# DLRM tower: five embedding tables looked up by one-hot matmul, interaction rows packed by triples, PSUM banks of the MLP shared

A Trainium2 kernel in raw Bass, reviewed for correctness before it was run.

## The reference

~~~python
import numpy as np
import jax
import jax.numpy as jnp
def _softmax(x, axis=-1):
    return jax.nn.softmax(x, axis=axis)
def _gelu(x):
    return jax.nn.gelu(x, approximate=True)
def _silu(x):
    return jax.nn.silu(x)
def _sigmoid(x):
    return jax.nn.sigmoid(x)
def _layernorm(x, axis=-1, eps=1e-05):
    m = jnp.mean(x, axis=axis, keepdims=True)
    v = jnp.var(x, axis=axis, keepdims=True)
    return (x - m) / jnp.sqrt(v + eps)
def _scatter_add(tgt, idx, src, axis=0):
    return tgt.at[idx].add(src)
def _segment_sum(src, seg, n):
    return jax.ops.segment_sum(src, seg, n)
kernel_name = 'mk_dlrm_tower_d1_rec_r8_c88e78'
def setup_inputs(seed: int=0):
    np.random.seed(seed)
    _w = jnp.asarray
    def _rec_inputs():
        import jax
        import jax.numpy as jnp
        _tk = jax.random.key(seed)
        ids = jnp.stack([jax.random.randint(jax.random.fold_in(_tk, 200 + f), (2048,), 0, v, jnp.int32) for f, v in enumerate([1250, 1000, 125000, 1250, 1250, 1250, 12500, 1000, 12500, 12500, 1250, 1000, 12500, 1250, 1250, 1250, 1000, 1250, 1000, 1000, 12500, 1000, 1250, 1000, 1250, 1000])], axis=1)
        tbl_0 = 0.05 * jax.random.normal(jax.random.fold_in(_tk, 500 + 0), (1250, 128), jnp.float32)
        tbl_1 = 0.05 * jax.random.normal(jax.random.fold_in(_tk, 500 + 1), (1000, 128), jnp.float32)
        tbl_2 = 0.05 * jax.random.normal(jax.random.fold_in(_tk, 500 + 2), (125000, 128), jnp.float32)
        tbl_3 = 0.05 * jax.random.normal(jax.random.fold_in(_tk, 500 + 3), (1250, 128), jnp.float32)
        tbl_4 = 0.05 * jax.random.normal(jax.random.fold_in(_tk, 500 + 4), (1250, 128), jnp.float32)
        tbl_5 = 0.05 * jax.random.normal(jax.random.fold_in(_tk, 500 + 5), (1250, 128), jnp.float32)
        tbl_6 = 0.05 * jax.random.normal(jax.random.fold_in(_tk, 500 + 6), (12500, 128), jnp.float32)
        tbl_7 = 0.05 * jax.random.normal(jax.random.fold_in(_tk, 500 + 7), (1000, 128), jnp.float32)
        tbl_8 = 0.05 * jax.random.normal(jax.random.fold_in(_tk, 500 + 8), (12500, 128), jnp.float32)
        tbl_9 = 0.05 * jax.random.normal(jax.random.fold_in(_tk, 500 + 9), (12500, 128), jnp.float32)
        tbl_10 = 0.05 * jax.random.normal(jax.random.fold_in(_tk, 500 + 10), (1250, 128), jnp.float32)
        tbl_11 = 0.05 * jax.random.normal(jax.random.fold_in(_tk, 500 + 11), (1000, 128), jnp.float32)
        tbl_12 = 0.05 * jax.random.normal(jax.random.fold_in(_tk, 500 + 12), (12500, 128), jnp.float32)
        tbl_13 = 0.05 * jax.random.normal(jax.random.fold_in(_tk, 500 + 13), (1250, 128), jnp.float32)
        tbl_14 = 0.05 * jax.random.normal(jax.random.fold_in(_tk, 500 + 14), (1250, 128), jnp.float32)
        tbl_15 = 0.05 * jax.random.normal(jax.random.fold_in(_tk, 500 + 15), (1250, 128), jnp.float32)
        tbl_16 = 0.05 * jax.random.normal(jax.random.fold_in(_tk, 500 + 16), (1000, 128), jnp.float32)
        tbl_17 = 0.05 * jax.random.normal(jax.random.fold_in(_tk, 500 + 17), (1250, 128), jnp.float32)
        tbl_18 = 0.05 * jax.random.normal(jax.random.fold_in(_tk, 500 + 18), (1000, 128), jnp.float32)
        tbl_19 = 0.05 * jax.random.normal(jax.random.fold_in(_tk, 500 + 19), (1000, 128), jnp.float32)
        tbl_20 = 0.05 * jax.random.normal(jax.random.fold_in(_tk, 500 + 20), (12500, 128), jnp.float32)
        tbl_21 = 0.05 * jax.random.normal(jax.random.fold_in(_tk, 500 + 21), (1000, 128), jnp.float32)
        tbl_22 = 0.05 * jax.random.normal(jax.random.fold_in(_tk, 500 + 22), (1250, 128), jnp.float32)
        tbl_23 = 0.05 * jax.random.normal(jax.random.fold_in(_tk, 500 + 23), (1000, 128), jnp.float32)
        tbl_24 = 0.05 * jax.random.normal(jax.random.fold_in(_tk, 500 + 24), (1250, 128), jnp.float32)
        tbl_25 = 0.05 * jax.random.normal(jax.random.fold_in(_tk, 500 + 25), (1000, 128), jnp.float32)
        _rk = jax.random.fold_in(_tk, 7)
        r_bottom_output = -0.000520686 + 1.00062 * jax.random.normal(jax.random.fold_in(_rk, 101), (2048, 128), jnp.float32)
        W_top1 = 0.0456912 * jax.random.normal(jax.random.fold_in(_tk, 801), (479, 512), jnp.float32)
        W_top2 = 0.0441942 * jax.random.normal(jax.random.fold_in(_tk, 802), (512, 256), jnp.float32)
        W_top3 = 0.0625 * jax.random.normal(jax.random.fold_in(_tk, 803), (256, 1), jnp.float32)
        b_top1 = jnp.zeros((512,), jnp.float32)
        b_top2 = jnp.zeros((256,), jnp.float32)
        return (r_bottom_output, ids, tbl_0, tbl_1, tbl_2, tbl_3, tbl_4, tbl_5, tbl_6, tbl_7, tbl_8, tbl_9, tbl_10, tbl_11, tbl_12, tbl_13, tbl_14, tbl_15, tbl_16, tbl_17, tbl_18, tbl_19, tbl_20, tbl_21, tbl_22, tbl_23, tbl_24, tbl_25, W_top1, b_top1, W_top2, b_top2, W_top3)
    r_bottom_output, ids, tbl_0, tbl_1, tbl_2, tbl_3, tbl_4, tbl_5, tbl_6, tbl_7, tbl_8, tbl_9, tbl_10, tbl_11, tbl_12, tbl_13, tbl_14, tbl_15, tbl_16, tbl_17, tbl_18, tbl_19, tbl_20, tbl_21, tbl_22, tbl_23, tbl_24, tbl_25, W_top1, b_top1, W_top2, b_top2, W_top3 = _rec_inputs()
    def _L0_rec_setup():
        import jax, jax.numpy as jnp
        import numpy as np
        NUM_FEATURES = 27
        _TRIU_I, _TRIU_J = np.triu_indices(NUM_FEATURES, k=1)
        key = jax.random.key(seed)
        k1, k2 = jax.random.split(key)
        bottom_output = jax.random.normal(k1, (2048, 128), dtype=jnp.float32)
        embeddings = jax.random.normal(k2, (2048, 26, 128), dtype=jnp.float32)
        return {'bottom_output': bottom_output, 'embeddings': embeddings}
    _L0_rec_all = _L0_rec_setup()
    _L0_rec_in = {k: v for k, v in _L0_rec_all.items() if k in ()}
    del _L0_rec_all
    return {'r_bottom_output': r_bottom_output, 'ids': ids, 'tbl_0': tbl_0, 'tbl_1': tbl_1, 'tbl_2': tbl_2, 'tbl_3': tbl_3, 'tbl_4': tbl_4, 'tbl_5': tbl_5, 'tbl_6': tbl_6, 'tbl_7': tbl_7, 'tbl_8': tbl_8, 'tbl_9': tbl_9, 'tbl_10': tbl_10, 'tbl_11': tbl_11, 'tbl_12': tbl_12, 'tbl_13': tbl_13, 'tbl_14': tbl_14, 'tbl_15': tbl_15, 'tbl_16': tbl_16, 'tbl_17': tbl_17, 'tbl_18': tbl_18, 'tbl_19': tbl_19, 'tbl_20': tbl_20, 'tbl_21': tbl_21, 'tbl_22': tbl_22, 'tbl_23': tbl_23, 'tbl_24': tbl_24, 'tbl_25': tbl_25, 'W_top1': W_top1, 'b_top1': b_top1, 'W_top2': W_top2, 'b_top2': b_top2, 'W_top3': W_top3}
def reference(r_bottom_output, ids, tbl_0, tbl_1, tbl_2, tbl_3, tbl_4, tbl_5, tbl_6, tbl_7, tbl_8, tbl_9, tbl_10, tbl_11, tbl_12, tbl_13, tbl_14, tbl_15, tbl_16, tbl_17, tbl_18, tbl_19, tbl_20, tbl_21, tbl_22, tbl_23, tbl_24, tbl_25, W_top1, b_top1, W_top2, b_top2, W_top3):
    import jax
    import jax.numpy as jnp
    def _L0_rec_ref(bottom_output, embeddings):
        import jax, jax.numpy as jnp
        import numpy as np
        NUM_FEATURES = 27
        _TRIU_I, _TRIU_J = np.triu_indices(NUM_FEATURES, k=1)
        all_emb = jnp.concatenate([bottom_output[:, None, :], embeddings], axis=1)
        gram = jnp.einsum('bfd,bgd->bfg', all_emb, all_emb)
        return gram[:, _TRIU_I, _TRIU_J]
    e = jnp.stack([tbl_0[ids[:, 0]], tbl_1[ids[:, 1]], tbl_2[ids[:, 2]], tbl_3[ids[:, 3]], tbl_4[ids[:, 4]], tbl_5[ids[:, 5]], tbl_6[ids[:, 6]], tbl_7[ids[:, 7]], tbl_8[ids[:, 8]], tbl_9[ids[:, 9]], tbl_10[ids[:, 10]], tbl_11[ids[:, 11]], tbl_12[ids[:, 12]], tbl_13[ids[:, 13]], tbl_14[ids[:, 14]], tbl_15[ids[:, 15]], tbl_16[ids[:, 16]], tbl_17[ids[:, 17]], tbl_18[ids[:, 18]], tbl_19[ids[:, 19]], tbl_20[ids[:, 20]], tbl_21[ids[:, 21]], tbl_22[ids[:, 22]], tbl_23[ids[:, 23]], tbl_24[ids[:, 24]], tbl_25[ids[:, 25]]], axis=1)
    z = _L0_rec_ref(r_bottom_output, e)
    z = z.reshape(z.shape[0], -1)
    h = jnp.concatenate([z, r_bottom_output], axis=1)
    h = jnp.maximum(h @ W_top1 + b_top1, 0.0)
    h = jnp.maximum(h @ W_top2 + b_top2, 0.0)
    y = h @ W_top3
    return y
_drawn_inputs = setup_inputs
def setup_inputs(seed=0):
    import zlib
    import numpy as np
    out = dict(_drawn_inputs(seed))
    spreads = {'b_top1': (0.0, 0.1), 'b_top2': (0.0, 0.1)}
    factors = {}
    for name, (base, spread) in spreads.items():
        noise = np.random.default_rng([zlib.crc32(name.encode()), seed]).standard_normal(out[name].shape)
        drawn = base * np.exp(spread * noise) if base else spread * noise
        out[name] = jnp.asarray(drawn.astype(out[name].dtype))
    for name, factor in factors.items():
        out[name] = (out[name] * factor).astype(out[name].dtype)
    return out
~~~

## The kernel before

This version passed the check below.

~~~python
from contextlib import ExitStack
import numpy as np
import concourse.bass as bass
from concourse import mybir
ACT = mybir.ActivationFunctionType
ALU = mybir.AluOpType
F32 = mybir.dt.float32
I32 = mybir.dt.int32
P = 128
NUM_TABLES = 26
F = NUM_TABLES + 1
GROUP = 4
GROUPS = [list(range(a, min(a + GROUP, F))) for a in range(1, F, GROUP)]
NG = len(GROUPS)
QUAD = 32
NQUAD = P // QUAD
HALVES = 2
PER_QUAD = P // HALVES // NQUAD
PAIR = 2 * P
def pair_rows():
    pieces, row = [], 0
    for f in range(F - 1):
        g = f + 1
        while g < F:
            n = min(F - g, P - row % P)
            pieces.append((f, g, row // P, row % P, n))
            g += n
            row += n
    return pieces, row
PIECES, NPAIRS = pair_rows()
ZCHUNKS = -(-NPAIRS // P)
def tower(nc, bottomT, ids, tables, W1, b1, W2, b2, W3, out):
    B = bottomT.shape[1]
    TILES = B // P
    NPAIR_TILES = B // PAIR
    H1, H2 = W1.shape[1], W2.shape[1]
    M1, M2 = H1 // P, H2 // P
    chunk_rows = [min(P, NPAIRS - P * c) for c in range(ZCHUNKS)] + [P]
    chunk_first = [P * c for c in range(ZCHUNKS)] + [NPAIRS]
    PACKED = 16 * len(PIECES)
    with ExitStack() as ctx:
        def sb(name, shape, dt=F32):
            return ctx.enter_context(nc.sbuf_tensor(name, shape, dt))
        def sem(name):
            return ctx.enter_context(nc.semaphore(name))
        identity = sb("identity", [P, P])
        ids_all = sb("ids_all", [P, TILES + 1, NUM_TABLES], I32)
        ids_now = [sb(f"ids_now{p}", [P, NUM_TABLES], I32) for p in range(2)]
        rows = [sb(f"rows{p}", [P, F, P]) for p in range(2)]
        embT = [sb(f"embT{p}", [P, P, F]) for p in range(2)]
        bottom = sb("bottom", [P, B])
        gram = sb("gram", [F, F, PAIR])
        z = sb("z", [P, ZCHUNKS, PAIR])
        w1 = sb("w1", [P, ZCHUNKS + 1, H1])
        w2 = sb("w2", [P, M1, H2])
        w3 = sb("w3", [P, M2])
        bias1 = sb("bias1", [P, M1])
        bias2 = sb("bias2", [P, M2])
        h1 = sb("h1", [P, M1, PAIR])
        h2 = sb("h2", [P, M2, PAIR])
        y = sb("y", [1, PAIR])
        turned = [ctx.enter_context(nc.psum_tensor(f"turned{b}", [P, GROUP, P], F32)) for b in range(2)]
        gram_ps = [ctx.enter_context(nc.psum_tensor(f"gram_ps{h}", [P, PER_QUAD, F], F32)) for h in range(HALVES)]
        h1_ps = [ctx.enter_context(nc.psum_tensor(f"h1_ps{b}", [P, 512], F32)) for b in range(2)]
        h2_ps = [ctx.enter_context(nc.psum_tensor(f"h2_ps{b}", [P, 512], F32)) for b in range(2)]
        y_ps = h1_ps[0][0:1, 0:PAIR]
        ids_loaded = sem("ids_loaded")
        bottom_loaded = sem("bottom_loaded")
        weights_loaded = sem("weights_loaded")
        identity_zero = sem("identity_zero")
        identity_ready = sem("identity_ready")
        pad_ready = sem("pad_ready")
        ids_staged = sem("ids_staged")
        tile_begun = sem("tile_begun")
        gathered = [[sem(f"gathered{p}_{g}") for g in range(NG)] for p in range(2)]
        group_turned = sem("group_turned")
        group_placed = sem("group_placed")
        bottom_placed = sem("bottom_placed")
        gram_done = sem("gram_done")
        gram_moved = sem("gram_moved")
        z_packed = sem("z_packed")
        h1_done = sem("h1_done")
        h1_ready = sem("h1_ready")
        h2_done = sem("h2_done")
        h2_ready = sem("h2_ready")
        y_done = sem("y_done")
        y_ready = sem("y_ready")
        y_stored = sem("y_stored")
        WEIGHT_LOADS = len(chunk_rows) + 4
        block = ctx.enter_context(nc.Block())
        @block.sync
        def _(sp):
            sp.dma_start(ids_all[:, 0:TILES, :], ids.rearrange("(t p) f -> p t f", p=P)).then_inc(ids_loaded, 16)
            sp.dma_start(bottom[:], bottomT).then_inc(bottom_loaded, 16)
            def pack(i, first):
                if not first:
                    sp.wait_ge(h1_done, M1 * i)
                    sp.wait_ge(ids_loaded, 16)
                sp.wait_ge(gram_moved, 2 * HALVES * (i + 1))
                for f, g, chunk, row, n in PIECES:
                    sp.dma_start(z[row:row + n, chunk, :], gram[g:g + n, f, :]).then_inc(z_packed, 16)
            pack(0, True)
            with sp.Fori(1, NPAIR_TILES) as i:
                pack(i, False)
        @block.gpsimd
        def _(pool):
            pool.memset(identity[:], 0.0).then_inc(identity_zero, 1)
            pool.wait_ge(identity_zero, 1)
            pool.affine_select(out=identity[:], in_=identity[:], compare_op=ALU.not_equal, fill=1.0, base=0,
                               pattern=[[-1, P]], channel_multiplier=1).then_inc(identity_ready, 1)
            def gather(i, p, first):
                if not first:
                    pool.wait_ge(group_turned, NG * (2 * i + p - 1))
                pool.wait_ge(ids_staged, 2 * i + p + 1)
                pool.sem_inc(tile_begun, 1)
                for g, features in enumerate(GROUPS):
                    for f in features:
                        pool.indirect_dma_start(
                            rows[p][:, f, :], None, tables[f - 1],
                            bass.IndirectOffsetOnAxis(ap=ids_now[p][:, f - 1:f], axis=0),
                        ).then_inc(gathered[p][g], 16)
            for p in range(2):
                gather(0, p, True)
            with pool.Fori(1, NPAIR_TILES) as i:
                for p in range(2):
                    gather(i, p, False)
        @block.tensor
        def _(pe):
            def turn(i, p, first):
                for g, features in enumerate(GROUPS):
                    b = (NG * p + g) % 2
                    pe.wait_ge(gathered[p][g], 16 * len(features) * (i + 1))
                    if not (first and NG * p + g < 2):
                        pe.wait_ge(group_placed, NG * (2 * i + p) + g - 1)
                    for k, f in enumerate(features):
                        mm = pe.transpose(turned[b][:, k, :], rows[p][:, f, :], identity[:])
                    mm.then_inc(group_turned, 1)
            def grams(i, p, first):
                pe.wait_ge(group_placed, NG * (2 * i + p + 1))
                pe.wait_ge(bottom_placed, 2 * i + p + 1)
                for h in range(HALVES):
                    if not (first and p == 0):
                        pe.wait_ge(gram_moved, HALVES * (2 * i + p - 1) + h + 1)
                    for q in range(PER_QUAD):
                        for c in range(NQUAD):
                            e = embT[p][:, (h * NQUAD + c) * PER_QUAD + q, :]
                            mm = pe.matmul(gram_ps[h][QUAD * c:QUAD * c + F, q, :], e, e, start=True, stop=True)
                    mm.then_inc(gram_done, 1)
            def mlp(j, first):
                pe.wait_ge(z_packed, PACKED * (j + 1))
                for m in range(M1):
                    if m == 0 and not first:
                        pe.wait_ge(y_ready, j)
                    if m >= 2:
                        pe.wait_ge(h1_ready, M1 * j + m - 1)
                    for k, n in enumerate(chunk_rows):
                        x = z[0:n, k, :] if k < ZCHUNKS else bottom[:, bass.ds(PAIR * j, PAIR)]
                        mm = pe.matmul(h1_ps[m % 2][:, 0:PAIR], w1[0:n, k, P * m:P * m + P], x,
                                       start=(k == 0), stop=(k == ZCHUNKS))
                    mm.then_inc(h1_done, 1)
                for m in range(M2):
                    for k in range(M1):
                        if m == 0:
                            pe.wait_ge(h1_ready, M1 * j + k + 1)
                        mm = pe.matmul(h2_ps[m % 2][:, 0:PAIR], w2[:, k, P * m:P * m + P], h1[:, k, :],
                                       start=(k == 0), stop=(k == M1 - 1))
                    mm.then_inc(h2_done, 1)
                for k in range(M2):
                    pe.wait_ge(h2_ready, M2 * j + k + 1)
                    mm = pe.matmul(y_ps, w3[:, k:k + 1], h2[:, k, :], start=(k == 0), stop=(k == M2 - 1))
                mm.then_inc(y_done, 1)
            pe.wait_ge(identity_ready, 1)
            for p in range(2):
                turn(0, p, True)
                grams(0, p, True)
            pe.wait_ge(weights_loaded, 16 * WEIGHT_LOADS)
            pe.wait_ge(bottom_loaded, 16)
            turn(1, 0, False)
            grams(1, 0, False)
            mlp(0, True)
            turn(1, 1, False)
            grams(1, 1, False)
            with pe.Fori(2, NPAIR_TILES) as i:
                turn(i, 0, False)
                grams(i, 0, False)
                mlp(i - 1, False)
                turn(i, 1, False)
                grams(i, 1, False)
            mlp(NPAIR_TILES - 1, False)
        @block.vector
        def _(dve):
            def stage_ids(t, slot):
                dve.tensor_copy(ids_now[slot][:], ids_all[:, bass.ds(t, 1), :].rearrange("p a f -> p (a f)")).then_inc(ids_staged, 1)
            def place(i, p, first):
                if not first:
                    dve.wait_ge(gram_done, HALVES * (2 * i + p - 1))
                dve.tensor_copy(embT[p][:, :, 0], bottom[:, bass.ds(P * (2 * i + p), P)]).then_inc(bottom_placed, 1)
                for g, features in enumerate(GROUPS):
                    n = len(features)
                    dve.wait_ge(group_turned, NG * (2 * i + p) + g + 1)
                    dve.tensor_copy(embT[p][:, :, features[0]:features[0] + n],
                                    turned[(NG * p + g) % 2][:, 0:n, :].rearrange("p f s -> p s f"),
                                    ).then_inc(group_placed, 1)
            dve.memset(ids_all[:, TILES, :], 0).then_inc(pad_ready, 1)
            dve.wait_ge(ids_loaded, 16)
            stage_ids(0, 0)
            dve.wait_ge(bottom_loaded, 16)
            dve.wait_ge(pad_ready, 1)
            stage_ids(1, 1)
            place(0, 0, True)
            stage_ids(2, 0)
            place(0, 1, True)
            with dve.Fori(1, NPAIR_TILES) as i:
                stage_ids(2 * i + 1, 1)
                place(i, 0, False)
                stage_ids(2 * i + 2, 0)
                place(i, 1, False)
        @block.scalar
        def _(act):
            for k, n in enumerate(chunk_rows):
                act.dma_start(w1[0:n, k, :], W1[chunk_first[k]:chunk_first[k] + n, :]).then_inc(weights_loaded, 16)
            act.dma_start(w2[:], W2.rearrange("(k p) n -> p k n", p=P)).then_inc(weights_loaded, 16)
            for tile, dram in ((w3, W3), (bias1, b1), (bias2, b2)):
                act.dma_start(tile[:], dram).then_inc(weights_loaded, 16)
            def move_gram(i, p, first):
                if p == 0 and not first:
                    act.wait_ge(z_packed, PACKED * i)
                for h in range(HALVES):
                    act.wait_ge(gram_done, HALVES * (2 * i + p) + h + 1)
                    for c in range(NQUAD):
                        s = P * p + (h * NQUAD + c) * PER_QUAD
                        ins = act.copy(gram[:, :, s:s + PER_QUAD],
                                       gram_ps[h][QUAD * c:QUAD * c + F, :, :].rearrange("f s g -> f g s"))
                    ins.then_inc(gram_moved, 1)
            def mlp(j, first):
                for m in range(M1):
                    act.wait_ge(h1_done, M1 * j + m + 1)
                    if m == 0 and not first:
                        act.wait_ge(h2_done, M2 * j)
                    act.activation(h1[:, m, :], h1_ps[m % 2][:, 0:PAIR], ACT.Relu, bias=bias1[:, m:m + 1]).then_inc(h1_ready, 1)
                for m in range(M2):
                    act.wait_ge(h2_done, M2 * j + m + 1)
                    if m == 0 and not first:
                        act.wait_ge(y_done, j)
                    act.activation(h2[:, m, :], h2_ps[m % 2][:, 0:PAIR], ACT.Relu, bias=bias2[:, m:m + 1]).then_inc(h2_ready, 1)
                act.wait_ge(y_done, j + 1)
                if not first:
                    act.wait_ge(y_stored, 16 * j)
                act.copy(y[:], y_ps).then_inc(y_ready, 1)
                act.wait_ge(y_ready, j + 1)
                act.dma_start(out[:, bass.ds(PAIR * j, PAIR)], y[:]).then_inc(y_stored, 16)
            for p in range(2):
                move_gram(0, p, True)
            act.wait_ge(weights_loaded, 16 * WEIGHT_LOADS)
            move_gram(1, 0, False)
            mlp(0, True)
            move_gram(1, 1, False)
            with act.Fori(2, NPAIR_TILES) as i:
                move_gram(i, 0, False)
                mlp(i - 1, False)
                move_gram(i, 1, False)
            mlp(NPAIR_TILES - 1, False)
            act.wait_ge(y_stored, 16 * NPAIR_TILES)
def kernel(**inputs):
    import concourse.bacc as bacc
    from concourse.bass_utils import run_bass_kernel_spmd
    nc = bacc.Bacc("TRN2", target_bir_lowering=False, num_devices=1)
    arrays = {}
    def dram(name, a):
        arrays[name] = np.ascontiguousarray(a)
        return nc.dram_tensor(name, arrays[name].shape, mybir.dt.from_np(arrays[name].dtype), kind="ExternalInput").ap()
    bottomT = dram("bottomT", np.asarray(inputs["r_bottom_output"]).T)
    ids = dram("ids", inputs["ids"])
    tables = [dram(f"tbl_{n}", inputs[f"tbl_{n}"]) for n in range(NUM_TABLES)]
    W1 = dram("W1", inputs["W_top1"])
    b1 = dram("b1", np.asarray(inputs["b_top1"]).reshape(-1, P).T)
    W2 = dram("W2", inputs["W_top2"])
    b2 = dram("b2", np.asarray(inputs["b_top2"]).reshape(-1, P).T)
    W3 = dram("W3", np.asarray(inputs["W_top3"]).reshape(-1, P).T)
    B = arrays["ids"].shape[0]
    out = nc.dram_tensor("out", (1, B), F32, kind="ExternalOutput").ap()
    tower(nc, bottomT, ids, tables, W1, b1, W2, b2, W3, out)
    r = run_bass_kernel_spmd(nc, [arrays], core_ids=[0])
    return np.asarray(r.results[0]["out"]).reshape(B, 1)
~~~

## The change

Five of the 1000-row tables stop going through indirect DMA. Each is held in SBUF as three bf16 parts whose sum restores the fp32 value, and a one-hot matmul selects the rows directly in transposed form.
The feature-pair packing is rewritten so that nine DMAs per pair of tiles move three gram columns each. `w1` is laid out to match, with zeros at duplicate and diagonal rows.
The two MLP layers now share two PSUM banks, which frees two banks for the lookups. `embT` becomes one buffer covering a pair of tiles.

~~~diff
--- before.py
+++ after.py
@@ -4,41 +4,54 @@
 from concourse import mybir
 ACT = mybir.ActivationFunctionType
 ALU = mybir.AluOpType
 F32 = mybir.dt.float32
+BF16 = mybir.dt.bfloat16
 I32 = mybir.dt.int32
 P = 128
 NUM_TABLES = 26
 F = NUM_TABLES + 1
+LOOKED_UP = (17, 20, 22, 24, 26)
+GATHERED = [f for f in range(1, F) if f not in LOOKED_UP]
 GROUP = 4
-GROUPS = [list(range(a, min(a + GROUP, F))) for a in range(1, F, GROUP)]
+PARTS = 3
+def evenly_spaced(features, most):
+    runs = []
+    for f in features:
+        run = runs[-1] if runs else []
+        if run and len(run) < most and (len(run) == 1 or f - run[-1] == run[-1] - run[-2]):
+            run.append(f)
+        else:
+            runs.append([f])
+    return runs
+GROUPS = evenly_spaced(GATHERED, GROUP)
 NG = len(GROUPS)
+NL = len(LOOKED_UP)
 QUAD = 32
 NQUAD = P // QUAD
 HALVES = 2
 PER_QUAD = P // HALVES // NQUAD
 PAIR = 2 * P
-def pair_rows():
-    pieces, row = [], 0
-    for f in range(F - 1):
-        g = f + 1
-        while g < F:
-            n = min(F - g, P - row % P)
-            pieces.append((f, g, row // P, row % P, n))
-            g += n
-            row += n
-    return pieces, row
-PIECES, NPAIRS = pair_rows()
-ZCHUNKS = -(-NPAIRS // P)
-def tower(nc, bottomT, ids, tables, W1, b1, W2, b2, W3, out):
+CHUNKS = 3
+TRIPLES = []
+ZROWS = 0
+for t in range(0, F - 1, CHUNKS):
+    TRIPLES.append((t, t + 1, ZROWS, F - 1 - t))
+    ZROWS += F - 1 - t
+assert ZROWS <= P
+def tower(nc, bottomT, ids, ids_rows, tables, W1, b1, W2, b2, W3, out):
     B = bottomT.shape[1]
     TILES = B // P
     NPAIR_TILES = B // PAIR
     H1, H2 = W1.shape[1], W2.shape[1]
     M1, M2 = H1 // P, H2 // P
-    chunk_rows = [min(P, NPAIRS - P * c) for c in range(ZCHUNKS)] + [P]
-    chunk_first = [P * c for c in range(ZCHUNKS)] + [NPAIRS]
-    PACKED = 16 * len(PIECES)
+    chunk_rows = [ZROWS] * CHUNKS + [P]
+    NPAIRS = F * (F - 1) // 2
+    V = tables[LOOKED_UP[0] - 1].shape[0]
+    VCHUNKS = -(-V // P)
+    VROWS = V // VCHUNKS
+    assert VROWS * VCHUNKS == V and all(tables[f - 1].shape[0] == V for f in LOOKED_UP)
+    PACKED = 16 * len(TRIPLES)
     with ExitStack() as ctx:
         def sb(name, shape, dt=F32):
             return ctx.enter_context(nc.sbuf_tensor(name, shape, dt))
         def sem(name):
@@ -46,13 +59,19 @@
         identity = sb("identity", [P, P])
         ids_all = sb("ids_all", [P, TILES + 1, NUM_TABLES], I32)
         ids_now = [sb(f"ids_now{p}", [P, NUM_TABLES], I32) for p in range(2)]
         rows = [sb(f"rows{p}", [P, F, P]) for p in range(2)]
-        embT = [sb(f"embT{p}", [P, P, F]) for p in range(2)]
+        embT = sb("embT", [P, PAIR, F])
+        row_number_i = sb("row_number_i", [P, VCHUNKS], I32)
+        row_number = sb("row_number", [P, VCHUNKS])
+        ids_wide = sb("ids_wide", [P, NL, B], I32)
+        onehot = [sb(f"onehot{b}", [P, VCHUNKS, PAIR], BF16) for b in range(2)]
+        small = [sb(f"small{b}", [P, VCHUNKS, P]) for b in range(2)]
+        parts = sb("parts", [P, NL, PARTS, VCHUNKS, P], BF16)
         bottom = sb("bottom", [P, B])
         gram = sb("gram", [F, F, PAIR])
-        z = sb("z", [P, ZCHUNKS, PAIR])
-        w1 = sb("w1", [P, ZCHUNKS + 1, H1])
+        z = sb("z", [P, CHUNKS, PAIR])
+        w1 = sb("w1", [P, CHUNKS + 1, H1])
         w2 = sb("w2", [P, M1, H2])
         w3 = sb("w3", [P, M2])
         bias1 = sb("bias1", [P, M1])
         bias2 = sb("bias2", [P, M2])
@@ -60,11 +79,11 @@
         h2 = sb("h2", [P, M2, PAIR])
         y = sb("y", [1, PAIR])
         turned = [ctx.enter_context(nc.psum_tensor(f"turned{b}", [P, GROUP, P], F32)) for b in range(2)]
         gram_ps = [ctx.enter_context(nc.psum_tensor(f"gram_ps{h}", [P, PER_QUAD, F], F32)) for h in range(HALVES)]
-        h1_ps = [ctx.enter_context(nc.psum_tensor(f"h1_ps{b}", [P, 512], F32)) for b in range(2)]
-        h2_ps = [ctx.enter_context(nc.psum_tensor(f"h2_ps{b}", [P, 512], F32)) for b in range(2)]
-        y_ps = h1_ps[0][0:1, 0:PAIR]
+        looked_ps = [ctx.enter_context(nc.psum_tensor(f"looked_ps{b}", [P, 512], F32)) for b in range(2)]
+        mlp_ps = [ctx.enter_context(nc.psum_tensor(f"mlp_ps{b}", [P, 512], F32)) for b in range(2)]
+        y_ps = mlp_ps[0][0:1, 0:PAIR]
         ids_loaded = sem("ids_loaded")
         bottom_loaded = sem("bottom_loaded")
         weights_loaded = sem("weights_loaded")
         identity_zero = sem("identity_zero")
@@ -75,8 +94,17 @@
         gathered = [[sem(f"gathered{p}_{g}") for g in range(NG)] for p in range(2)]
         group_turned = sem("group_turned")
         group_placed = sem("group_placed")
         bottom_placed = sem("bottom_placed")
+        wide_loaded = sem("wide_loaded")
+        numbers_made = sem("numbers_made")
+        numbers_ready = sem("numbers_ready")
+        small_loaded = [sem(f"small_loaded{b}") for b in range(2)]
+        part_done = sem("part_done")
+        onehot_built = sem("onehot_built")
+        looked_up = sem("looked_up")
+        lookup_placed = sem("lookup_placed")
+        w1_zero = sem("w1_zero")
         gram_done = sem("gram_done")
         gram_moved = sem("gram_moved")
         z_packed = sem("z_packed")
         h1_done = sem("h1_done")
@@ -85,21 +113,36 @@
         h2_ready = sem("h2_ready")
         y_done = sem("y_done")
         y_ready = sem("y_ready")
         y_stored = sem("y_stored")
-        WEIGHT_LOADS = len(chunk_rows) + 4
+        WEIGHT_LOADS = F - 1 + 1 + 4
+        PART_STEPS = 2 * PARTS - 1
+        def uses_before(i, n):
+            if n >= 2:
+                return NL * i + n - 1
+            return NL * i - (NL - n) % 2
         block = ctx.enter_context(nc.Block())
         @block.sync
         def _(sp):
             sp.dma_start(ids_all[:, 0:TILES, :], ids.rearrange("(t p) f -> p t f", p=P)).then_inc(ids_loaded, 16)
             sp.dma_start(bottom[:], bottomT).then_inc(bottom_loaded, 16)
+            for n, f in enumerate(LOOKED_UP):
+                sp.dma_start(ids_wide[:, n, :], ids_rows[n:n + 1, :].to_broadcast([P, B])).then_inc(wide_loaded, 16)
+            sp.wait_ge(w1_zero, 1)
+            w1_row = 0
+            for f in range(F - 1):
+                first_f, first_g, row, n = TRIPLES[f // CHUNKS]
+                row += f + 1 - first_g
+                n = F - 1 - f
+                sp.dma_start(w1[row:row + n, f - first_f, :], W1[w1_row:w1_row + n, :]).then_inc(weights_loaded, 16)
+                w1_row += n
+            sp.dma_start(w1[:, CHUNKS, :], W1[NPAIRS:NPAIRS + P, :]).then_inc(weights_loaded, 16)
             def pack(i, first):
                 if not first:
                     sp.wait_ge(h1_done, M1 * i)
-                    sp.wait_ge(ids_loaded, 16)
                 sp.wait_ge(gram_moved, 2 * HALVES * (i + 1))
-                for f, g, chunk, row, n in PIECES:
-                    sp.dma_start(z[row:row + n, chunk, :], gram[g:g + n, f, :]).then_inc(z_packed, 16)
+                for f, g, row, n in TRIPLES:
+                    sp.dma_start(z[row:row + n, :, :], gram[g:g + n, f:f + CHUNKS, :]).then_inc(z_packed, 16)
             pack(0, True)
             with sp.Fori(1, NPAIR_TILES) as i:
                 pack(i, False)
         @block.gpsimd
@@ -107,8 +150,9 @@
             pool.memset(identity[:], 0.0).then_inc(identity_zero, 1)
             pool.wait_ge(identity_zero, 1)
             pool.affine_select(out=identity[:], in_=identity[:], compare_op=ALU.not_equal, fill=1.0, base=0,
                                pattern=[[-1, P]], channel_multiplier=1).then_inc(identity_ready, 1)
+            pool.iota(row_number_i[:], pattern=[[VROWS, VCHUNKS]], base=0, channel_multiplier=1).then_inc(numbers_made, 1)
             def gather(i, p, first):
                 if not first:
                     pool.wait_ge(group_turned, NG * (2 * i + p - 1))
                 pool.wait_ge(ids_staged, 2 * i + p + 1)
@@ -125,8 +169,19 @@
                 for p in range(2):
                     gather(i, p, False)
         @block.tensor
         def _(pe):
+            def look_up(i, first):
+                for n in range(NL):
+                    pe.wait_ge(onehot_built, NL * i + n + 1)
+                    if not (first and n < 2):
+                        pe.wait_ge(lookup_placed, uses_before(i, n))
+                    for c in range(VCHUNKS):
+                        for part in range(PARTS):
+                            mm = pe.matmul(looked_ps[n % 2][:, 0:PAIR], parts[0:VROWS, n, part, c, :],
+                                           onehot[n % 2][0:VROWS, c, :], start=(c == 0 and part == 0),
+                                           stop=(c == VCHUNKS - 1 and part == PARTS - 1))
+                    mm.then_inc(looked_up, 1)
             def turn(i, p, first):
                 for g, features in enumerate(GROUPS):
                     b = (NG * p + g) % 2
                     pe.wait_ge(gathered[p][g], 16 * len(features) * (i + 1))
@@ -136,15 +191,16 @@
                         mm = pe.transpose(turned[b][:, k, :], rows[p][:, f, :], identity[:])
                     mm.then_inc(group_turned, 1)
             def grams(i, p, first):
                 pe.wait_ge(group_placed, NG * (2 * i + p + 1))
-                pe.wait_ge(bottom_placed, 2 * i + p + 1)
+                pe.wait_ge(bottom_placed, i + 1)
+                pe.wait_ge(lookup_placed, NL * (i + 1))
                 for h in range(HALVES):
                     if not (first and p == 0):
                         pe.wait_ge(gram_moved, HALVES * (2 * i + p - 1) + h + 1)
                     for q in range(PER_QUAD):
                         for c in range(NQUAD):
-                            e = embT[p][:, (h * NQUAD + c) * PER_QUAD + q, :]
+                            e = embT[:, P * p + (h * NQUAD + c) * PER_QUAD + q, :]
                             mm = pe.matmul(gram_ps[h][QUAD * c:QUAD * c + F, q, :], e, e, start=True, stop=True)
                     mm.then_inc(gram_done, 1)
             def mlp(j, first):
                 pe.wait_ge(z_packed, PACKED * (j + 1))
@@ -153,35 +209,39 @@
                         pe.wait_ge(y_ready, j)
                     if m >= 2:
                         pe.wait_ge(h1_ready, M1 * j + m - 1)
                     for k, n in enumerate(chunk_rows):
-                        x = z[0:n, k, :] if k < ZCHUNKS else bottom[:, bass.ds(PAIR * j, PAIR)]
-                        mm = pe.matmul(h1_ps[m % 2][:, 0:PAIR], w1[0:n, k, P * m:P * m + P], x,
-                                       start=(k == 0), stop=(k == ZCHUNKS))
+                        x = z[0:n, k, :] if k < CHUNKS else bottom[:, bass.ds(PAIR * j, PAIR)]
+                        mm = pe.matmul(mlp_ps[m % 2][:, 0:PAIR], w1[0:n, k, P * m:P * m + P], x,
+                                       start=(k == 0), stop=(k == CHUNKS))
                     mm.then_inc(h1_done, 1)
                 for m in range(M2):
                     for k in range(M1):
                         if m == 0:
-                            pe.wait_ge(h1_ready, M1 * j + k + 1)
-                        mm = pe.matmul(h2_ps[m % 2][:, 0:PAIR], w2[:, k, P * m:P * m + P], h1[:, k, :],
+                            pe.wait_ge(h1_ready, M1 * j + max(k + 1, M1 - 1))
+                        mm = pe.matmul(mlp_ps[m % 2][:, 0:PAIR], w2[:, k, P * m:P * m + P], h1[:, k, :],
                                        start=(k == 0), stop=(k == M1 - 1))
                     mm.then_inc(h2_done, 1)
                 for k in range(M2):
                     pe.wait_ge(h2_ready, M2 * j + k + 1)
                     mm = pe.matmul(y_ps, w3[:, k:k + 1], h2[:, k, :], start=(k == 0), stop=(k == M2 - 1))
                 mm.then_inc(y_done, 1)
             pe.wait_ge(identity_ready, 1)
+            pe.wait_ge(part_done, PART_STEPS * NL)
+            look_up(0, True)
             for p in range(2):
                 turn(0, p, True)
                 grams(0, p, True)
             pe.wait_ge(weights_loaded, 16 * WEIGHT_LOADS)
             pe.wait_ge(bottom_loaded, 16)
+            look_up(1, False)
             turn(1, 0, False)
             grams(1, 0, False)
             mlp(0, True)
             turn(1, 1, False)
             grams(1, 1, False)
             with pe.Fori(2, NPAIR_TILES) as i:
+                look_up(i, False)
                 turn(i, 0, False)
                 grams(i, 0, False)
                 mlp(i - 1, False)
                 turn(i, 1, False)
@@ -190,36 +250,69 @@
         @block.vector
         def _(dve):
             def stage_ids(t, slot):
                 dve.tensor_copy(ids_now[slot][:], ids_all[:, bass.ds(t, 1), :].rearrange("p a f -> p (a f)")).then_inc(ids_staged, 1)
+            def build_onehots(i, first):
+                for n in range(NL):
+                    if not (first and n < 2):
+                        dve.wait_ge(looked_up, uses_before(i, n))
+                    for c in range(VCHUNKS):
+                        ins = dve.tensor_scalar(onehot[n % 2][:, c, :], ids_wide[:, n, bass.ds(PAIR * i, PAIR)],
+                                                row_number[:, c:c + 1], None, ALU.is_equal)
+                    ins.then_inc(onehot_built, 1)
+            def place_bottom(i, first):
+                if not first:
+                    dve.wait_ge(gram_done, 2 * HALVES * i)
+                dve.tensor_copy(embT[:, :, 0], bottom[:, bass.ds(PAIR * i, PAIR)]).then_inc(bottom_placed, 1)
             def place(i, p, first):
                 if not first:
                     dve.wait_ge(gram_done, HALVES * (2 * i + p - 1))
-                dve.tensor_copy(embT[p][:, :, 0], bottom[:, bass.ds(P * (2 * i + p), P)]).then_inc(bottom_placed, 1)
                 for g, features in enumerate(GROUPS):
                     n = len(features)
+                    step = features[1] - features[0] if n > 1 else 1
                     dve.wait_ge(group_turned, NG * (2 * i + p) + g + 1)
-                    dve.tensor_copy(embT[p][:, :, features[0]:features[0] + n],
+                    dve.tensor_copy(embT[:, P * p:P * p + P, features[0]:features[-1] + 1:step],
                                     turned[(NG * p + g) % 2][:, 0:n, :].rearrange("p f s -> p s f"),
                                     ).then_inc(group_placed, 1)
             dve.memset(ids_all[:, TILES, :], 0).then_inc(pad_ready, 1)
             dve.wait_ge(ids_loaded, 16)
             stage_ids(0, 0)
-            dve.wait_ge(bottom_loaded, 16)
+            dve.memset(w1[:], 0.0).then_inc(w1_zero, 1)
             dve.wait_ge(pad_ready, 1)
             stage_ids(1, 1)
+            dve.wait_ge(numbers_made, 1)
+            dve.tensor_copy(row_number[:], row_number_i[:]).then_inc(numbers_ready, 1)
+            for n in range(NL):
+                x = small[n % 2][0:VROWS]
+                dve.wait_ge(small_loaded[n % 2], 16 * (n // 2 + 1))
+                for part in range(PARTS):
+                    dve.tensor_copy(parts[0:VROWS, n, part], x).then_inc(part_done, 1)
+                    if part < PARTS - 1:
+                        dve.wait_ge(part_done, PART_STEPS * n + 2 * part + 1)
+                        dve.tensor_tensor(x, x, parts[0:VROWS, n, part], ALU.subtract).then_inc(part_done, 1)
+                        dve.wait_ge(part_done, PART_STEPS * n + 2 * part + 2)
+            dve.wait_ge(numbers_ready, 1)
+            dve.wait_ge(wide_loaded, 16 * NL)
+            build_onehots(0, True)
+            dve.wait_ge(bottom_loaded, 16)
+            place_bottom(0, True)
             place(0, 0, True)
             stage_ids(2, 0)
             place(0, 1, True)
             with dve.Fori(1, NPAIR_TILES) as i:
                 stage_ids(2 * i + 1, 1)
+                build_onehots(i, False)
+                place_bottom(i, False)
                 place(i, 0, False)
                 stage_ids(2 * i + 2, 0)
                 place(i, 1, False)
         @block.scalar
         def _(act):
-            for k, n in enumerate(chunk_rows):
-                act.dma_start(w1[0:n, k, :], W1[chunk_first[k]:chunk_first[k] + n, :]).then_inc(weights_loaded, 16)
+            for n, f in enumerate(LOOKED_UP):
+                if n >= 2:
+                    act.wait_ge(part_done, PART_STEPS * (n - 1))
+                act.dma_start(small[n % 2][0:VROWS], tables[f - 1].rearrange("(c p) d -> p c d", p=VROWS)
+                              ).then_inc(small_loaded[n % 2], 16)
             act.dma_start(w2[:], W2.rearrange("(k p) n -> p k n", p=P)).then_inc(weights_loaded, 16)
             for tile, dram in ((w3, W3), (bias1, b1), (bias2, b2)):
                 act.dma_start(tile[:], dram).then_inc(weights_loaded, 16)
             def move_gram(i, p, first):
@@ -231,32 +324,41 @@
                         s = P * p + (h * NQUAD + c) * PER_QUAD
                         ins = act.copy(gram[:, :, s:s + PER_QUAD],
                                        gram_ps[h][QUAD * c:QUAD * c + F, :, :].rearrange("f s g -> f g s"))
                     ins.then_inc(gram_moved, 1)
+            def place_lookups(i, first):
+                if not first:
+                    act.wait_ge(gram_done, 2 * HALVES * i)
+                for n, f in enumerate(LOOKED_UP):
+                    act.wait_ge(looked_up, NL * i + n + 1)
+                    act.copy(embT[:, :, f], looked_ps[n % 2][:, 0:PAIR]).then_inc(lookup_placed, 1)
             def mlp(j, first):
                 for m in range(M1):
                     act.wait_ge(h1_done, M1 * j + m + 1)
                     if m == 0 and not first:
                         act.wait_ge(h2_done, M2 * j)
-                    act.activation(h1[:, m, :], h1_ps[m % 2][:, 0:PAIR], ACT.Relu, bias=bias1[:, m:m + 1]).then_inc(h1_ready, 1)
+                    act.activation(h1[:, m, :], mlp_ps[m % 2][:, 0:PAIR], ACT.Relu, bias=bias1[:, m:m + 1]).then_inc(h1_ready, 1)
                 for m in range(M2):
                     act.wait_ge(h2_done, M2 * j + m + 1)
                     if m == 0 and not first:
                         act.wait_ge(y_done, j)
-                    act.activation(h2[:, m, :], h2_ps[m % 2][:, 0:PAIR], ACT.Relu, bias=bias2[:, m:m + 1]).then_inc(h2_ready, 1)
+                    act.activation(h2[:, m, :], mlp_ps[m % 2][:, 0:PAIR], ACT.Relu, bias=bias2[:, m:m + 1]).then_inc(h2_ready, 1)
                 act.wait_ge(y_done, j + 1)
                 if not first:
                     act.wait_ge(y_stored, 16 * j)
                 act.copy(y[:], y_ps).then_inc(y_ready, 1)
                 act.wait_ge(y_ready, j + 1)
                 act.dma_start(out[:, bass.ds(PAIR * j, PAIR)], y[:]).then_inc(y_stored, 16)
+            place_lookups(0, True)
             for p in range(2):
                 move_gram(0, p, True)
             act.wait_ge(weights_loaded, 16 * WEIGHT_LOADS)
+            place_lookups(1, False)
             move_gram(1, 0, False)
             mlp(0, True)
             move_gram(1, 1, False)
             with act.Fori(2, NPAIR_TILES) as i:
+                place_lookups(i, False)
                 move_gram(i, 0, False)
                 mlp(i - 1, False)
                 move_gram(i, 1, False)
             mlp(NPAIR_TILES - 1, False)
@@ -270,15 +372,16 @@
         arrays[name] = np.ascontiguousarray(a)
         return nc.dram_tensor(name, arrays[name].shape, mybir.dt.from_np(arrays[name].dtype), kind="ExternalInput").ap()
     bottomT = dram("bottomT", np.asarray(inputs["r_bottom_output"]).T)
     ids = dram("ids", inputs["ids"])
+    ids_rows = dram("ids_rows", np.asarray(inputs["ids"]).T[[f - 1 for f in LOOKED_UP]])
     tables = [dram(f"tbl_{n}", inputs[f"tbl_{n}"]) for n in range(NUM_TABLES)]
     W1 = dram("W1", inputs["W_top1"])
     b1 = dram("b1", np.asarray(inputs["b_top1"]).reshape(-1, P).T)
     W2 = dram("W2", inputs["W_top2"])
     b2 = dram("b2", np.asarray(inputs["b_top2"]).reshape(-1, P).T)
     W3 = dram("W3", np.asarray(inputs["W_top3"]).reshape(-1, P).T)
     B = arrays["ids"].shape[0]
     out = nc.dram_tensor("out", (1, B), F32, kind="ExternalOutput").ap()
-    tower(nc, bottomT, ids, tables, W1, b1, W2, b2, W3, out)
+    tower(nc, bottomT, ids, ids_rows, tables, W1, b1, W2, b2, W3, out)
     r = run_bass_kernel_spmd(nc, [arrays], core_ids=[0])
     return np.asarray(r.results[0]["out"]).reshape(B, 1)
~~~

## The check

The check is the build for the chip, then a run in the instruction-level simulator with its race detector on. The run must end, and the outputs must be finite and agree with the reference within bounds. The ways it can end:

A. it passes
B. a data race: two accesses to the same memory (SBUF, PSUM or DRAM) that nothing orders, a PSUM bank conflict among them
C. a semaphore race: a wait that different increments can meet, or an increment or clear that is not ordered with a wait and can change what the wait sees
D. deadlock or hang: instructions wait on each other for ever, whether the build finds the cycle, the simulator stops, or the run times out
E. NaN or inf turns up in an output or on the way
F. wrong values: finite, but they differ from the reference by more than the check allows
G. a read of memory that was never written or still holds another tile's data, or an access out of bounds
H. the build refuses the kernel: no space, an operand or instruction that the hardware rules do not allow, or a check of the builder such as low-precision accumulation
I. the chip stops the program with an error

## The review, before the run

**Buffer-reuse waits (`uses_before`), least trusted.** NL = 5, so slot 0 serves n = 0, 2, 4 and slot 1 serves n = 1, 3. For n >= 2, `NL * i + n - 1` is exact.
For n = 0, slot 0 was last used by n = 4 of the previous trip, which needs `NL*i`. The formula `NL * i - (NL - n) % 2` gives `NL*i - 1`, one short. For n = 1 it gives `NL*i`, one more than needed. Whether other waits cover n = 0:
- `looked_ps[0]`: before `look_up(i)`, PE has run `grams(i-1, ...)` with `pe.wait_ge(lookup_placed, NL * (i + 1))`. For trip i-1 that is `NL*i`, so ACT's n = 4 copy is finished.
- `onehot[0]`: before `build_onehots(i)`, DVE has finished `place(i-1, 1)`, which waits on `group_turned` from transposes PE issues after `look_up(i-1)`. PE matmuls complete in order (Trainium skill, "TensorE: Matmul & The Clock Gate"). The earlier version already relied on this by incrementing only on the last transpose of a group.

Both gaps are covered.

**Shared `mlp_ps`.**
- h1 m = 2, 3 wait for `h1_ready` 4j+1 and 4j+2.
- h2 m = 0 (bank 0) first waits for 4j+3, so h1 m = 2 has been read. Its k = 3 waits for 4j+4, which frees bank 1 before h2 m = 1.
- y in bank 0 waits for `h2_ready` 2j+1.
- The next trip's m = 0 waits for `y_ready` j. Its m = 1 is covered by the earlier `h2_ready` 2j wait in the y loop.

**`embT`.** `place_lookups` and `place_bottom` wait for `gram_done` 4i. `place(i, p)` waits for 2(2i+p-1), which covers its own half. ACT and DVE write interleaved columns concurrently, but the elements are disjoint: DVE's `21:26:2` takes 21, 23, 25 and ACT takes 22, 24. A detector that compares bounding ranges would object. All 27 columns are written before `grams`, by the `bottom_placed`, `group_placed` and `lookup_placed` waits.

**Counts.**
- GROUPS is four runs of 4, [18,19] and [21,23,25], so NG = 6 and bank parity still alternates.
- `part_done` rises by 5 per table, 25 in all; the DVE waits 5n+1 to 5n+4 match. ACT reloads `small` at 5, 10, 15, after the slot's earlier table is finished.
- `weights_loaded`: 26 + 1 + 4 = 31 DMAs from two queues, waited on only at the full total.
- `z_packed`: nine DMAs, 144 per trip. `wide_loaded`: 80.

**Progress.** PE runs `look_up(i)` after `grams(i-1, 1)`. DVE builds one-hots after `place(i-1, 1)` and before its wait on `gram_done` 4i. ACT reaches `place_lookups(i)` after moving the previous grams. No cycle was found. The initial chain `small` → `part_done` → one-hot → lookup also resolves. The dropped `ids_loaded` wait on SP protected nothing that `pack` touches.

**Packing.** Triple sizes 26, 23, …, 2 sum to 126 rows. For t = 24, `gram[25:27, 24:27]` is in bounds. `row += f + 1 - first_g` puts the weight for (f, g) at the z row holding gram[g, f]. Diagonal and repeated rows meet the zeros of `dve.memset(w1[:], 0.0)`, which SP waits for. The weight rows sum to 351, then the bottom block follows.

**Lookup layout and numerics.** All five tables have 1000 rows = 8 × 125. Iota gives p + 125c, matching `"(c p) d -> p c d"`. The lookup matmuls never read partitions 125–127. Three bf16 parts carry the fp32 mantissa, the one-hot is exact, and ids are small integers exact in fp32.

**Space.** SBUF sums to about 204,300 bytes per partition. The Trainium skill ("SBUF — State Buffer") gives about 208 KiB usable. It fits with some 8 KiB spare. PSUM stays at eight banks. Builder risk remains in the stepped slice, `to_broadcast`, the int32 compare with an fp32 scalar, and extra loop registers.

Chances: A 76%, B 9%, C 2%, D 3%, E 1%, F 3%, G 1%, H 5%, I 0%.

Forecast: A

## The result

The version passed the check.

## An earlier try

An earlier version of this change failed with a data race:

~~~text
PsumBankConflict: PSUM bank conflict (core 0): Activation READ(mlp_ps0) and the earlier PE WRITE(mlp_ps0) both use PSUM bank 6, partitions 0-31, and nothing orders them: the earlier instruction is PE instruction #705 and engine Activation is only synchronized with PE instructions through #699. Two engines may not access one 2048-byte PSUM bank within the same 32-partition quadrant at the same time, reads included and whether or not their bytes overlap (here partitions 0-127 on PE and 0-127 on Activation): the bank is one single-ported RAM per partition and the hardware does not arbitrate. On trn2 the NEFF runs to completion and NRT reports TRAINIUM_NC_ERROR_TYPE_PSUM_COLLISION (NRT_EXEC_COMPLETED_WITH_ERR, code 1004), a colliding read can return corrupted data and a colliding Activation or DVE write is mostly dropped; measured for every pairing of a PE write, an Activation read or write and a DVE read or write in one block, clean across quadrants and across banks. Order the two with a semaphore wait, or put them on different banks. (neuron-cc's scheduler fences such pairs, in a pass concourse does not run; Tile serializes the accesses to each PSUM bank.)
[cut]
~~~

From that version to this one:

~~~diff
--- before.py
+++ after.py
@@ -217,7 +217,7 @@
                 for m in range(M2):
                     for k in range(M1):
                         if m == 0:
-                            pe.wait_ge(h1_ready, M1 * j + k + 1)
+                            pe.wait_ge(h1_ready, M1 * j + max(k + 1, M1 - 1))
                         mm = pe.matmul(mlp_ps[m % 2][:, 0:PAIR], w2[:, k, P * m:P * m + P], h1[:, k, :],
                                        start=(k == 0), stop=(k == M1 - 1))
                     mm.then_inc(h2_done, 1)
~~~

## Why

The earlier try decides the riskiest place, the shared `mlp_ps` banks.

**h1 to h2 in bank 0.** With M1 = 4, `mlp_ps[m % 2]` puts h1 m = 0 and 2 and h2 m = 0 in bank 0. ACT has read h1 m = 2 only when `h1_ready` reaches 4j+3.
The failing version waited for `M1 * j + k + 1`, so the k = 0 matmul of h2 named only 4j+1, with 4j+2 already required before h1 m = 3, and could start while m = 2 was unread. That matches the report: an Activation read of `mlp_ps0` unordered with an earlier PE write of it. By k = 2, where the old wait reached 4j+3, k = 0 and 1 had already written.
That wait was sufficient in the kernel before, where `h1_ps` and `h2_ps` were separate. Beyond the conflict, a `start=True` write there would also have replaced sums that ACT had yet to read; the report does not say whether that happened.
The passing version has `max(k + 1, M1 - 1)`, so the waits are 4j+3, 4j+3, 4j+3 and 4j+4. The first frees bank 0. The last makes `h1[:, 3]` ready and frees bank 1 before h2 m = 1. This is the only line that differs between the two versions.

**The rest of the `mlp_ps` cycle.** y shares bank 0 with h2 m = 0 and first waits for `h2_ready` 2j+1. The next h1 m = 0 waits for `y_ready`. The next h1 m = 1 needs h2 m = 1 read, which the k = 1 wait of the y loop already required.

**Lookup slots.** `uses_before(i, 0)` gives 5i-1, although slot 0 was last used by n = 4 of the trip before, which is use 5i. The named wait is one short, and other waits cover it.
- PE reaches `look_up(i, False)` after `grams` of the trip before, which waited for `lookup_placed` 5i.
- DVE reaches `build_onehots(i, False)` after `place(i-1, 1)`, whose `group_turned` waits name transposes that follow `look_up` in PE order.

The tool's wording, "only synchronized with PE instructions through #699", fits a detector that counts a wait on a later PE instruction as covering the earlier ones. Calling `build_onehots(i)` ahead of `place(i-1, 1)` would leave the cover standing, since `place(i-1, 0)` also waits for transposes that follow `look_up(i-1)`; calling it ahead of `place(i-1, 0)` would remove the second cover (not run).

**`embT`.** There is now one buffer for a pair. `place_bottom` and `place_lookups` write both halves, so they wait for `gram_done` 4i, when all grams of the trip before are done. A wait of 4i-2 would no longer name the grams of the second half; the `looked_up` waits that precede these writes name PE work after those grams and would still stand behind it (not run). ACT and DVE write different columns, and `grams` waits for `bottom_placed`, `group_placed` and `lookup_placed`.

**Packing.** The nine triples fill 126 rows. Each also carries diagonal and repeated entries, which must meet zero weights. `dve.memset(w1[:], 0.0)` supplies them, and `sp.wait_ge(w1_zero, 1)` orders it before the weight DMAs. PE waits for all 31 loads. Without the memset, those weights would be unwritten memory (not run).

**Numbers.** Three bf16 parts of 8 significant bits each cover the 24 of fp32. Each subtraction waits on `part_done` for the copy it reads, and the next copy waits for the subtraction. Row numbers up to 999 compare exactly.

**Not settled.** No run strips the covering waits from the lookup slots, so it is not shown that 5i-1 alone would be reported. Counting matmuls and transposes alone from 1, #699 is the last matmul of h1 m = 2 in `mlp(0)` and #705 is the k = 1 matmul of h2 m = 0, whose old wait named 2; the tool's own way of numbering is not shown.

## On a chip

No chip run is shown. The reuse of `onehot[0]` rests on matmuls completing in program order, which the Trainium skill's page "TensorE: Matmul & The Clock Gate" states from traces. How the chip rounds the fp32 to bf16 copies is not shown, though a split by rounding or by truncation would still leave three parts of 8 bits.

## The review in hindsight

The forecast was right. The deciding step was "h2 m = 0 (bank 0) first waits for 4j+3, so h1 m = 2 has been read." It evaluates the wait at k = 0 and compares it with the last reader of the bank. The earlier try failed at this wait, which named 4j+1 at k = 0 and 4j+2 at k = 1 in place of 4j+3.

The ranking is a mild flaw. The review named `uses_before` as the place of least trust and treated `mlp_ps` as a short list, while the evidence shows the shared bank had the thinner margin: one wait, with nothing else behind it. The `uses_before` gap was real, and the review closed it with the correct two covers.

The worry that a detector comparing bounding ranges would object to ACT and DVE writing interleaved columns of `embT` did not come true.

## What to carry to other kernels

When two stages that had their own PSUM banks are made to share them, recompute every first write into a bank against the last read by the earlier stage. A wait that was right for data readiness, such as `k + 1`, need not cover bank reuse. Check it at the first matmul, because a wait reached later in the accumulation comes after the bank has been overwritten. Where a reuse wait is one short, check whether another wait covers it, and on which order of calls that cover depends.
